# A change to a kernel

A Trainium2 kernel in raw Bass. Each change is traced through the code before it is run; then its result is given, and at the end why.

## The inputs

The reference program's inputs, by name, type and shape:

~~~text
L0_attn_x: float32 [2, 4096, 256]
L0_attn_time_mix_k: float32 [256]
L0_attn_time_mix_v: float32 [256]
L0_attn_time_mix_r: float32 [256]
L0_attn_W_k: float32 [256, 256]
L0_attn_W_v: float32 [256, 256]
L0_attn_W_r: float32 [256, 256]
L0_attn_W_o: float32 [256, 256]
L0_attn_time_decay: float32 [256]
L0_attn_time_first: float32 [256]
L0_ffn_w1_w: float32 [1024, 256]
L0_ffn_w1_s: float32 [1024]
L0_ffn_w2_w: float32 [1024, 256]
L0_ffn_w2_s: float32 [1024]
L0_ffn_h1_w: float32 [1024, 1024]
L0_ffn_h1_s: float32 [1024]
L0_ffn_h2_w: float32 [1024, 1024]
L0_ffn_h2_s: float32 [1024]
L0_ffn_w3_w: float32 [256, 1024]
L0_ffn_w3_s: float32 [256]
~~~

## The kernel

This version passes the check below. Parts that the changes do not touch are left out, as marked.

~~~python
import itertools
from contextlib import ExitStack
import numpy as np
from concourse import mybir
F32 = mybir.dt.float32
F32R = mybir.dt.float32r
BF16 = mybir.dt.bfloat16
U16 = mybir.dt.uint16
I32 = mybir.dt.int32
ALU = mybir.AluOpType
ACT = mybir.ActivationFunctionType
AX_X = mybir.AxisListType.X
P = 128
LN_EPS = 1e-5
WKV_EPS = 1e-9
WARM = (20, 1, 9)
CLAMP = 30.0
LOWEST = float(np.finfo(np.float32).min)
RSQRT_SEED = 0x5F3759DF - (1 << 22)
NEWTON_STEPS = 3
def stand_alone(eng, spare, tile):
    if not isinstance(tile, int):
        eng.sem_inc(spare, 1)
class Tally:
    def __init__(self, ctx, nc, name, per, unit=1, ahead=1, like=None):
        self.sem = like.sem if like else ctx.enter_context(nc.semaphore(name))
        self.per, self.unit, self.ahead = per, unit, ahead
    def start(self, eng):
        eng.sem_inc(self.sem, self.per * self.unit)
    def at(self, tile, k=None):
        k = self.per if k is None else k
        return tile * (self.per * self.unit) + (self.ahead * self.per + k) * self.unit
    def add(self, instruction):
        instruction.then_inc(self.sem, self.unit)
        return instruction
class Chain:
    def __init__(self, ctx, nc, name, per=0):
        self.sem = ctx.enter_context(nc.semaphore(name))
        self.per, self.n = per, 0
    def link(self, instruction):
        instruction.then_inc(self.sem, 1)
        self.n += 1
    def wait(self, eng, tile):
        eng.wait_ge(self.sem, tile * self.per + self.n)
    def end_tile(self):
        assert self.n == self.per, (self.n, self.per)
        self.n = 0
# ... lines 48 to 56 left out
        def by_chunk(name, per, same):
            return Tally(ctx, nc, name, per, 1, ahead, same)
        def by_seq(name, per, same):
            return Tally(ctx, nc, name, per, 1, seqs_ahead, same)
# ... lines 61 to 79 left out
def build(nc, x, vectors, w_mix, w_ffn, s3, out):
    n_seq, T, D = x.shape
    DC = D // P
    H = 1024
    HC = H // P
    TILE = 512
    SEG = TILE // n_seq
    HALVES = SEG // P
    NB = TILE // P
    NT = T // SEG
    SW = DC * TILE
    W12, HH, W3 = DC * H, HC * H, HC * D
    Q = HH // 4
    HALF = Q // 2
    QC = HC // 2
    STEPS, SLOTS = 7, 7
    HALF_STEPS = 2 * 2 * STEPS
    USES = HALF_STEPS // SLOTS
# ... lines 98 to 101 left out
    with ExitStack() as ctx:
        def sb(name, shape, dt=F32):
            return ctx.enter_context(nc.sbuf_tensor(name, shape, dt))
        def overlay(name, shape, dt):
            with nc.sbuf_tensor(name, shape, dt) as t:
                return t
        def tally(name, per, unit=1, ahead=1):
            return Tally(ctx, nc, name, per, unit, ahead)
        NW = 2 * W12 + W3
        CHECKS = (2, 2, 2, 1 + 8, 2 * 4)
        CHECK_AT = (0, 2, 4, 6, 15)
        DONE = (2, 4, 6, 17, 23)
# ... lines 114 to 145 left out
        stats = sb("stats", [P, NB, 6])
        moments = sb("moments", [P, NB, 2])
        half_var = sb("half_var", [P, NB])
        three_halves = sb("three_halves", [P, NB])
        shifted = sb("shifted", [P, NB], I32)
        rstd = sb("rstd", [P, NB])
        newton = sb("newton", [P, NB])
        mean_neg = sb("mean_neg", [P, NB])
        offset = sb("offset", [P, NB])
# ... lines 155 to 160 left out
        acc0, acc1, acc2 = (ctx.enter_context(nc.psum_tensor(f"acc{i}", [P, 1024], F32)) for i in range(3))
        att = ctx.enter_context(nc.psum_tensor("att", [P, 1024], F32))
        BANK = [t[:, 512 * h:512 * (h + 1)] for t in (acc0, acc1, acc2, att) for h in range(2)]
        PAIRS = [(BANK[a], BANK[a + 1]) for a in (0, 4, 6, 2, 0, 4, 2, 4)]
        REUSE = {4: 1, 5: 2, 6: 4, 7: 6}
        KVR_BANK = [2, 3, 0, 1, 2, 3]
        X = [acc0, acc2]
        Y = [acc2, acc0]
        Z = acc1
        B11, T1, B21, B22, T2, T3, T4, B12 = range(8)
        OPERANDS = [(B11, T1, B21, T2, B22, T3, T4), (B11, T1, T2, B22, T3, B21, T4)]
        A11, S1, A12, S2, S4, S3, A22, A21 = range(STEPS + 1)
        WEIGHTS = [(A11, S1, A12, S2, S4, S3, A22), (A11, S1, S2, S4, S3, A12, A22)]
        C12, C22 = 0, 1
        PLAIN_STEPS = 2 * 2 * 4
        PLAIN_WEIGHTS = (A11, A12, A21, A22)
        PLAIN_OPERANDS = ((B11, T1), (B21, B22))
        PLAIN_BANKS = [((acc2, att), (acc0, acc1)), ((acc2, acc0), (acc2, acc0))]
        GATE_BANKS = [[BANK[b] for b in order] for order in ((4, 5, 6, 7, 2, 3, 1, 6), (0, 1, 4, 5, 2, 3, 4, 5))]
        FIRST_BANKS = ([BANK[b] for b in (6, 7, 4, 5)], BANK[0:4])
        WO_BANKS = [[BANK[b] for b in pair] for pair in ((6, 7), (3, 1))]
        FLAG_BANK = [BANK[b] for b in (7, 0, 0, 4, 4)]
        PAIR_OF, ALL = (slice(0, 2), slice(2, 4)), slice(0, QC)
        eighth = [t[:, T4, :, :].rearrange("p c t -> p (c t)").rearrange("p (c o) -> p c o", c=2) for t in (op_hi, op_lo)]
        PLAIN_SLOTS = [[ring[:, k, :, :] for k in range(SLOTS)] + [eighth[l]] for l in range(2)]
        def flat(slot):
            return slot.rearrange("p c o -> p (c o)").bitcast(F32)
        scratch = nc.dram_tensor("scratch", [2, STEPS + 1, 2, P, HALF], F32, kind="Internal").ap()
        w_plain = nc.dram_tensor("w_plain", [P, W3], F32, kind="Internal").ap()
# ... lines 190 to 193 left out
        def by_seq(ap):
            return ap.rearrange("p c (n t) -> p c n t", n=n_seq)
        def by_block(ap):
            return ap.rearrange("p (b d) -> p b d", b=NB)
        now, before = seq[:, :, :, 1:], seq[:, :, :, 0:SEG]
        def ffn_weights(w):
            a = 0
            parts = []
            for n, c in ((W12, DC), (W12, DC), (W3, HC)):
                parts.append(w[:, a:a + n].rearrange("p (c o) -> p c o", c=c))
                a += n
            return parts
        ld_const = ctx.enter_context(nc.semaphore("ld_const"))
        ld_first = [ctx.enter_context(nc.semaphore(f"ld_first{n}")) for n in range(n_seq)]
        ld_w, through_w3, ld_s3 = (ctx.enter_context(nc.semaphore(n)) for n in ("ld_w", "through_w3", "ld_s3"))
        ld_raw = [[ctx.enter_context(nc.semaphore(f"ld_raw{l + 1}_{k}")) for k in range(4)] for l in range(2)]
        ld_eighth = [ctx.enter_context(nc.semaphore(f"ld_eighth{l + 1}")) for l in range(2)]
        sums = [ctx.enter_context(nc.semaphore(f"sums{l + 1}")) for l in range(2)]
        st_block = [[ctx.enter_context(nc.semaphore(f"st_block{l + 1}_{k}")) for k in range(4)] for l in range(2)]
        st_sum = [[ctx.enter_context(nc.semaphore(f"st_sum{l + 1}_{k}")) for k in range(4)] for l in range(2)]
        setup_pool = ctx.enter_context(nc.semaphore("setup_pool"))
        setup_dve = ctx.enter_context(nc.semaphore("setup_dve"))
        setup_ident = ctx.enter_context(nc.semaphore("setup_ident"))
        spare = ctx.enter_context(nc.semaphore("spare"))
        flag_sum = ctx.enter_context(nc.semaphore("flag_sum"))
        flag_set = ctx.enter_context(nc.semaphore("flag_set"))
        low_done = ctx.enter_context(nc.semaphore("low_done"))
        ld_stage = ctx.enter_context(nc.semaphore("ld_stage"))
        W1_AT, W2_AT, W3_AT = 0, W12, 2 * W12
        def part_of(t, a):
            return t[:, a:a + Q]
        A21_, A22_, A11_, A12_ = range(4)
        AREA = [part_of(stage2, 4 * HALF), part_of(stage2, 6 * HALF), part_of(stage1, 4 * HALF), part_of(stage1, 11 * HALF)]
        S3_, S1_, S2_, S4_ = AREA
        STAGE = [part_of(stage2, 0), part_of(stage2, 2 * HALF)]
        FIRST_BLOCKS = (A11_, A12_, A21_, A22_)
        first_chains = Chain(ctx, nc, "first_dve_chain"), Chain(ctx, nc, "first_pool_chain")
        FIRST = [Mixing(ctx, nc, DC, range(1), HALVES, SEG, FIRST_BANKS[0], by_block(norm_first), *first_chains, ahead=0, seqs_ahead=0)]
        FIRST.append(Mixing(ctx, nc, DC, range(1, 2), HALVES, SEG, FIRST_BANKS[1], by_block(norm_first), *first_chains, ahead=1, seqs_ahead=1,
                            like=FIRST[0]))
        WHOLE = Mixing(ctx, nc, DC, range(n_seq), HALVES, SEG, [BANK[b] for b in (6, 7, 6, 7)], by_block(norm[:]),
# ... lines 235 to 257 left out
        dve_last, st_last = (ctx.enter_context(nc.semaphore(n)) for n in ("dve_last", "st_last"))
        first_wo = ctx.enter_context(nc.semaphore("first_wo"))
        first_x1 = ctx.enter_context(nc.semaphore("first_x1"))
        first_num = ctx.enter_context(nc.semaphore("first_num"))
        first_y = ctx.enter_context(nc.semaphore("first_y"))
        first_moments = ctx.enter_context(nc.semaphore("first_moments"))
        first_seed = ctx.enter_context(nc.semaphore("first_seed"))
        first_rstd = ctx.enter_context(nc.semaphore("first_rstd"))
# ... lines 266 to 268 left out
        GATE, SILU, PROD = (first_gate, pe_b), (first_silu, act_silu), (first_prod, dve_prod)
# ... lines 270 to 276 left out
            def load_x(t):
                sp.wait_ge(WHOLE.act_seed.sem, WHOLE.act_seed.at(t - 1))
                stand_alone(sp, spare, t)
                for n in range(n_seq):
                    ld_x.add(sp.dma_start(x_in[:, HALVES * n:HALVES * (n + 1), :], x_tiles[n, t]))
            def keep_x1(t, parts=None):
                sp.wait_ge(WHOLE.act_x1.sem, WHOLE.act_x1.at(t))
                stand_alone(sp, spare, t)
                for n in range(n_seq):
                    st_x1.add(sp.dma_start(out_tiles[n, t], x1_next[:, HALVES * n:HALVES * (n + 1), :]))
            def stored(i):
                sp.wait_ge(st_out.sem, st_out.at(i))
                sp.sem_inc(sp_stored.sem, 1)
            def fill(n, src):
                ld_ring[n % SLOTS].add(sp.dma_start(ring[:, n % SLOTS, :, :].rearrange("p c o -> p (c o)").bitcast(F32), src))
            def load_ring(n):
                l, s, h = n // (2 * STEPS), n // 2 % STEPS, n % 2
                fill(n, scratch[l, WEIGHTS[l][s], h])
            def load_plain(l, n):
                if l == 0:
                    block = FIRST_BLOCKS[n // 2]
                    src = AREA[block][:, HALF * (n % 2):HALF * (n % 2 + 1)]
                    sp.wait_ge(ld_raw[0][block], 16)
                else:
                    src = scratch[1, PLAIN_WEIGHTS[n // 2], n % 2]
                    sp.wait_ge(st_block[1][n // 2], 16)
                if n < SLOTS:
                    fill(n, src)
                else:
                    sp.dma_start(flat(eighth[l]), src).then_inc(ld_eighth[l], 16)
            def refill(i, last=False):
                for n in range(HALF_STEPS - SLOTS if last else HALF_STEPS):
                    sp.wait_ge(pe_half.sem, pe_half.at(i, n + 1))
                    load_ring((n + SLOTS) % HALF_STEPS)
            def refill_plain(l, steps):
                for n in steps:
                    sp.wait_ge(pe_half.sem, pe_half.at(0, 8 * l + n + 1))
                    if l == 0:
                        load_plain(1, n)
                    else:
                        sp.sem_inc(ld_ring[n].sem, (USES - 2) * 16)
                        load_ring(n)
            def to_scratch(l, step, src, stored):
                sp.dma_start(scratch[l, step].rearrange("h p f -> p h f"), src.rearrange("p (h f) -> p h f", h=2)).then_inc(stored, 16)
            def raw_block(l, k):
                a = 2 * W12 + l * HH + k * Q
                return w_ffn[:, a:a + Q]
            def load_area(l, k):
                sp.dma_start(AREA[k], raw_block(l, k)).then_inc(ld_raw[l][k], 16)
            def keep_blocks(l, parts):
                for k in parts:
                    if l == 0:
                        sp.wait_ge(ld_raw[0][FIRST_BLOCKS[k]], 16)
                    src = AREA[FIRST_BLOCKS[k]] if l == 0 else raw_block(1, FIRST_BLOCKS[k])
                    to_scratch(l, PLAIN_WEIGHTS[k], src, st_block[l][k])
            def store_sum(l, k):
                step, src = ((S1, S1_), (S3, S3_), (S2, S2_), (S4, S4_))[k]
                sp.wait_ge(sums[l], k + 1)
                to_scratch(l, step, src, st_sum[l][k])
# ... lines 336 to 404 left out
            def keep_warm(n, moving, bank=BANK[3]):
                bank = bank[:, 0:moving.free_size()]
                for _ in range(n):
                    pe.matmul(bank, ident[:], moving, start=True, stop=True)
            def transposed(s, bank, b, c):
                return pe.transpose(bank[:, b * P:(b + 1) * P], s.tok[:, b, c * P:(c + 1) * P], ident[:])
            def transpose_x(s, t):
                pe.wait_ge(s.act_norm1.sem, s.act_norm1.at(t))
                for c in range(DC):
                    for b in s.blocks:
                        mm = transposed(s, s.banks[c], b, c)
                    s.pe_xT.add(mm)
# ... lines 417 to 468 left out
                def act(ap):
                    return ap if exact else ap.bitcast(F32)
# ... lines 471 to 526 left out
                def accumulate(b, k, chunks, start):
                    bank = Z[:, b * D:(b + 1) * D]
                    for c in range(QC):
                        at = (b % 2) * P
                        pe.matmul(bank, act(op_hi[:, k, c, at:at + P]), w3[:, chunks + c, :], start=(start and c == 0), stop=False,
                                  skip_group_check=True)
                        mm = pe.matmul(bank, act(op_lo[:, k, c, at:at + P]), w3[:, chunks + c, :], start=False,
                                       stop=(chunks > 0 and c == QC - 1), skip_group_check=True)
                    return mm
# ... lines 536 to 551 left out
                def sum_flags(k):
                    pe.wait_ge(low_done, DONE[k])
                    pe.matmul(FLAG_BANK[k][0:1, 0:CHECKS[k]], ones[:], low_sums[:, CHECK_AT[k]:CHECK_AT[k] + CHECKS[k]],
                              start=True, stop=True).then_inc(flag_sum, 1)
# ... lines 556 to 624 left out
                def begin_plain(l, s, row):
                    if l == 0:
                        pe.wait_ge(PROD[s].sem, PROD[s].at(0, ((2, 8), (2, 6))[s][row]))
                    elif s == 0:
                        used = (act_g11, act_g12)[row]
                        pe.wait_ge(used.sem, used.at(0, QC))
                    else:
                        used = (act_g11, act_g21)[row]
                        pe.wait_ge(used.sem, used.at(0, 2 * QC))
# ... lines 634 to 768 left out
            def normalise(s, src, done):
                for b in s.blocks:
                    done.add(act.activation(s.tok[:, b, :], src[:, b, :], ACT.Identity, bias=offset[:, b:b + 1], scale=rstd[:, b:b + 1]))
            def ln1(s, t):
                if s is WHOLE:
                    act.wait_ge(pool_rstd.sem, pool_rstd.at(t - 1, 1))
                else:
                    act.wait_ge(*((first_moments, 1), (first_rstd, 1))[FIRST.index(s)])
                normalise(s, x_in, s.act_norm1)
            def ln2(s, t):
                if isinstance(t, int) and t == 1:
                    act.wait_ge(first_moments, 4)
                elif s is WHOLE:
                    act.wait_ge(pool_rstd.sem, pool_rstd.at(t - 1, 2))
                else:
                    act.wait_ge(first_moments, 2 + FIRST.index(s))
                act.wait_ge(s.act_x1.sem, s.act_x1.at(t))
                normalise(s, x1_next, s.act_norm2)
            def copy_x(s, t):
                if s is WHOLE:
                    act.wait_ge(s.pool_num.sem, s.pool_num.at(t - 1))
                    act.wait_ge(s.act_x.sem, s.act_x.at(t - 1))
                s.act_x.add(act.activation(seq[:, :, s.seqs, 0:1], carry_x[:, :, s.seqs], ACT.Copy))
                for c in range(DC):
                    act.wait_ge(s.pe_xT.sem, s.pe_xT.at(t, c + 1))
                    s.act_x.add(act.activation(now[:, c, s.seqs], s.banks[c][:].rearrange("p (n t) -> p n t", n=n_seq)[:, s.seqs], ACT.Copy))
                act.wait_ge(s.act_x.sem, s.act_x.at(t, 3))
                s.act_x.add(act.activation(carry_x[:, :, s.seqs], seq[:, :, s.seqs, SEG:SEG + 1], ACT.Copy))
            def copy_kvr(s, t, chunks=range(3 * DC)):
                for j in chunks:
                    which, e = divmod(j, DC)
                    act.wait_ge(s.pe_kvr.sem, s.pe_kvr.at(t, j + 1))
                    s.act_kvr.add(act.activation((k_sb, v_sb, r_sb)[which][:, e, s.cols], s.banks[KVR_BANK[j]][:, s.cols], ACT.Copy))
            def exp(s, t, k):
                act.wait_ge(s.dve_pre.sem, s.dve_pre.at(t, (1, 2, 3, 4)[k] if isinstance(t, int) and t < 2 else (3, 4, 1, 2)[k]))
                ap, sign = ((fresh, -1.0), (norm_ch, 1.0), (mix_v, 1.0), (mix_k, -1.0))[k]
                s.act_exp.add(act.activation(ap[:, :, s.cols], ap[:, :, s.cols], ACT.Exp, scale=sign))
            def exp_r(s, t):
                act.wait_ge(s.act_kvr.sem, s.act_kvr.at(t))
                s.act_exp.add(act.activation(r_sb[:, :, s.cols], r_sb[:, :, s.cols], ACT.Exp, scale=-1.0))
            def seed_x(s, t):
                act.wait_ge(s.act_kvr.sem, s.act_kvr.at(t))
                if s is FIRST[1]:
                    act.wait_ge(PROD[0].sem, PROD[0].at(0, 7))
                if s is not WHOLE:
                    for b, bank in zip(s.blocks, WO_BANKS[FIRST.index(s)]):
                        seeded = act.activation(bank[:, s.cols], x_in[:, b, :], ACT.Copy)
                    s.act_seed.add(seeded)
                    return
                for j in s.pairs:
                    s.act_seed.add(act.activation(s.banks[j][:].rearrange("p (b d) -> p b d", b=2), x_in[:, 2 * j:2 * j + 2, :], ACT.Copy))
# ... lines 820 to 832 left out
            def round_x2(s, t):
                for c in range(DC):
                    act.wait_ge(s.pe_x2T.sem, s.pe_x2T.at(t, c + 1))
                    s.act_x2.add(act.activation(x2_hi[:, c, s.cols], s.banks[2 + c][:, s.cols], ACT.Copy))
            def silu(i, m):
                act.wait_ge(pe_a.sem, pe_a.at(i, m + 1))
                if m >= 2:
                    act.wait_ge(dve_prod.sem, dve_prod.at(i, m - 1))
                act_silu.add(act.activation(fresh[:, m % 2, :], PAIRS[m][0], ACT.Silu, scale=s1[:, m:m + 1]))
            def hi(ks, chunks, done, src=None):
                src = ks if src is None else src
                done.add(act.activation(op_hi[:, ks, chunks, :], blocks8[:, src, chunks, :], ACT.Copy))
            def hi01(i, g):
                act.wait_ge(dve_prod.sem, dve_prod.at(i, 2 * g + 2))
                act.wait_ge(dve_t1.sem, dve_t1.at(i, g + 1))
                hi(slice(B11, T1 + 1), PAIR_OF[g], act_hi01)
            def hi23(i, g):
                act.wait_ge(dve_prod.sem, dve_prod.at(i, QC + 2 * g + 2))
                hi(slice(B21, B22 + 1), PAIR_OF[g], act_hi23)
            def hi45(i, g):
                act.wait_ge(dve_t23.sem, dve_t23.at(i, g + 1))
                hi(slice(T2, T3 + 1), PAIR_OF[g], act_hi45)
            def hi6(i):
                act.wait_ge(dve_t4.sem, dve_t4.at(i))
                hi(T4, ALL, act_hi6)
            def part(i, l, k, src, dst, done):
                act.wait_ge(pe_half.sem, pe_half.at(i, 2 * STEPS * l + 2 * (OPERANDS[l].index(k) + 1)))
                done.add(act.activation(parts[:, dst, :, :], src[:].rearrange("p (m t) -> p m t", m=QC), ACT.Copy))
            def p1(i, l):
                act.wait_ge(pe_half.sem, pe_half.at(i, 2 * STEPS * l + 2))
                if l == 0:
                    act.wait_ge(dve_prod.sem, dve_prod.at(i))
                else:
                    act.wait_ge(act_g21.sem, act_g21.at(i, QC))
                act_p1.add(act.activation(Y[l][:], X[l][:], ACT.Copy))
            def p5(i, l):
                part(i, l, T1, Z, C22, act_p5)
            def u2(i, l):
                part(i, l, T2, X[l], C12, act_u2)
            def gelu(l, block, src, c, m, done):
                done.add(act.activation(blocks8[:, block, c, :], src, ACT.Gelu, scale=(sh1, sh2)[l][:, m:m + 1]))
            def g12(i, l):
                act.wait_ge(dve_c12.sem, dve_c12.at(i, l + 1))
                for c in range(QC):
                    gelu(l, B12, parts[:, C12, c, :], c, c, act_g12)
            def g22(i, l):
                act.wait_ge(dve_c22.sem, dve_c22.at(i, l + 1))
                for c in range(QC):
                    gelu(l, B22, parts[:, C22, c, :], c, QC + c, act_g22)
            def g11(i, l):
                act.wait_ge(pe_half.sem, pe_half.at(i, 2 * STEPS * l + 2 * (OPERANDS[l].index(B21) + 1)))
                for c in range(QC):
                    gelu(l, B11, Y[l][:, c * SEG:(c + 1) * SEG], c, c, act_g11)
            def g21(i, l):
                act.wait_ge(pe_half.sem, pe_half.at(i, 2 * STEPS * (l + 1)))
                for c in range(QC):
                    gelu(l, B21, X[l][:, c * SEG:(c + 1) * SEG], c, QC + c, act_g21)
            def hiB11(i):
                act.wait_ge(act_g11.sem, act_g11.at(i, QC))
                hi(B11, ALL, act_hiB11)
            def hiT1(i):
                act.wait_ge(dve_t1b.sem, dve_t1b.at(i))
                hi(T1, ALL, act_hiT1)
            def hiT23(i):
                act.wait_ge(dve_t23b.sem, dve_t23b.at(i))
                hi(slice(T2, T3 + 1), ALL, act_hiT23)
            def hiB22(i):
                act.wait_ge(act_g22.sem, act_g22.at(i, QC))
                hi(B22, ALL, act_hiB22)
            def hiB21(i):
                act.wait_ge(act_g21.sem, act_g21.at(i, QC))
                hi(B21, ALL, act_hiB21)
            def hiT4(i):
                act.wait_ge(dve_t4b.sem, dve_t4b.at(i))
                hi(T4, ALL, act_hiT4)
            def hiG12(i):
                act.wait_ge(act_g12.sem, act_g12.at(i))
                hi(T1, ALL, act_hiG12, B12)
            def hiG22(i):
                act.wait_ge(act_g22.sem, act_g22.at(i))
                hi(B22, ALL, act_hiG22)
            def hiG11(i):
                act.wait_ge(act_g11.sem, act_g11.at(i))
                hi(B11, ALL, act_hiG11)
            def hiG21(i):
                act.wait_ge(act_g21.sem, act_g21.at(i))
                hi(B21, ALL, act_hiG21)
            act.wait_ge(setup_pool, 2)
            def silu_first(n, m):
                act.wait_ge(GATE[n].sem, GATE[n].at(0, m + 1))
                if m >= 2:
                    act.wait_ge(PROD[n].sem, PROD[n].at(0, m - 1))
                SILU[n].add(act.activation(fresh[:, m % 2, FIRST[n].cols], GATE_BANKS[n][m][:, 0:SEG], ACT.Silu, scale=s1[:, m:m + 1]))
            def hi_first(n, row, g):
                act.wait_ge(PROD[n].sem, PROD[n].at(0, row * QC + 2 * g + 2))
                hi(PLAIN_OPERANDS[row][n], PAIR_OF[g], (first_hi, (act_hi01, act_hi23)[row])[n])
            def gelu_plain(l, row, s):
                done = ((act_g11, act_g12), (act_g21, act_g22))[row][s]
                src, block = PLAIN_BANKS[l][s][row], PLAIN_OPERANDS[row][s]
                if s == 0:
                    act.wait_ge(first_rows.sem, first_rows.at(0, 2 * l + row + 1))
                else:
                    act.wait_ge(pe_half.sem, pe_half.at(0, 8 * l + 4 * row + 4))
                for c in range(QC):
                    gelu(l, block, src[:, c * SEG:(c + 1) * SEG], c, row * QC + c, done)
            checked = [0]
            def check_piece(at, src, sem, value):
                act.wait_ge(sem, value)
                k = checked[0]
                checked[0] += 1
                act.wait_ge(low_done, k)
                n = src.free_size()
                act.activation(unused[:, 0:n], src.bitcast(U16).rearrange("p (n two) -> p n two", two=2)[:, :, 0], ACT.Copy,
                               accum_out=low_sums[:, at:at + 1]).then_inc(low_done, 1)
            def check_gate(k):
                check_piece(CHECK_AT[0] + k, STAGE[k], ld_stage, 16 * 2)
            def check_block(k):
                check_piece(CHECK_AT[1] + k, AREA[FIRST_BLOCKS[k]], ld_raw[0][FIRST_BLOCKS[k]], 16)
            def check_half(n):
                sem, value = (ld_ring[n].sem, ld_ring[n].at(0, 2)) if n < SLOTS else (ld_eighth[1], 16)
                check_piece(CHECK_AT[3] + n, flat(PLAIN_SLOTS[1][n]), sem, value)
            def check_w3():
                check_piece(CHECK_AT[3] + 8, w_raw[:, W3_AT:W3_AT + W3], through_w3, 16 * 2)
            def check_sum(l, k):
                check_piece(CHECK_AT[4] + 4 * l + k, (S1_, S3_, S2_, S4_)[k], sums[l], k + 1)
# ... lines 958 to 1157 left out
        def _(dve):
# ... lines 1159 to 1162 left out
            def link(s, instruction):
                s.dve_chain.link(instruction)
            def settle(s, t):
                s.dve_chain.wait(dve, t)
            def statistics(s, t, src):
                settle(s, t)
                for b in s.blocks:
                    link(s, dve.bn_stats(stats[:, b, :], src[:, b, :]))
                settle(s, t)
                stand_alone(dve, spare, t)
                for b in s.blocks:
                    link(s, dve.bn_aggr(moments[:, b, :], stats[:, b, :]))
            def seed(s, t, blocks, done):
                b = slice(blocks[0], blocks[-1] + 1)
                h, y = half_var[:, b], rstd[:, b]
                settle(s, t)
                link(s, dve.tensor_scalar(h, moments[:, b, 1], LN_EPS, 0.5, ALU.add, ALU.mult))
                settle(s, t)
                link(s, dve.tensor_scalar(shifted[:, b], h.bitcast(I32), 1, None, ALU.arith_shift_right))
                settle(s, t)
                done(dve.tensor_scalar(y.bitcast(I32), shifted[:, b], -1.0, float(RSQRT_SEED), ALU.mult, ALU.add))
            def newton_steps(s, blocks):
                b = slice(blocks[0], blocks[-1] + 1)
                h, y, u = half_var[:, b], rstd[:, b], newton[:, b]
                for _ in range(NEWTON_STEPS):
                    link(s, dve.tensor_tensor(u, y, y, ALU.mult))
                    settle(s, 0)
                    link(s, dve.scalar_tensor_tensor(u, u, -1.0, h, ALU.mult, ALU.mult))
                    settle(s, 0)
                    link(s, dve.scalar_tensor_tensor(y, u, 1.5, y, ALU.add, ALU.mult))
                    settle(s, 0)
                dve.scalar_tensor_tensor(offset[:, b], moments[:, b, 0], -1.0, y, ALU.mult, ALU.mult).then_inc(first_moments, 1)
            def reciprocal_deviation(s, t, blocks):
                seed(s, t, blocks, lambda instruction: link(s, instruction))
                settle(s, t)
                newton_steps(s, blocks)
            def ln1_statistics(s, t):
                statistics(s, t, x_in)
            def mix_difference(s, t):
                dve.wait_ge(s.act_x.sem, s.act_x.at(t, 1 + DC))
                link(s, dve.tensor_tensor(by_seq(norm_ch)[:, :, s.seqs], now[:, :, s.seqs], before[:, :, s.seqs], ALU.subtract))
                settle(s, t)
            def mix(s, t, which):
                dst, tm = ((mix_k, tmk), (mix_v, tmv), (mix_r, tmr))[which]
                if s is WHOLE and dst is mix_v:
                    dve.wait_ge(sp_stored.sem, sp_stored.at(t - 2))
                if s is WHOLE and dst is mix_r:
                    dve.wait_ge(pe_b.sem, pe_b.at(t - 1))
                for c in range(DC):
                    s.dve_mix.add(dve.scalar_tensor_tensor(
                        by_seq(dst[:])[:, c, s.seqs], by_seq(norm_ch)[:, c, s.seqs], tm[:, c:c + 1], before[:, c, s.seqs],
                        ALU.mult, ALU.add))
# ... lines 1215 to 1230 left out
            def now_exponents(s, t):
                k4, p4 = by_seq(k_sb[:])[:, :, s.seqs], before[:, :, s.seqs]
                dve.wait_ge(s.pe_kvr.sem, s.pe_kvr.at(t, DC))
                for c in range(DC):
                    link(s, dve.scalar_tensor_tensor(by_seq(mix_k[:])[:, c, s.seqs], k4[:, c], first[:, c:c + 1], p4[:, c], ALU.add, ALU.subtract))
            def next_exponents(s, t):
                k4, p4 = by_seq(k_sb[:])[:, :, s.seqs], before[:, :, s.seqs]
                for c in range(DC):
                    link(s, dve.scalar_tensor_tensor(by_seq(norm_ch)[:, c, s.seqs], p4[:, c], decay[:, c:c + 1], k4[:, c], ALU.add, ALU.subtract))
            def exponents(s, t):
                now_exponents(s, t)
                next_exponents(s, t)
                settle(s, t)
            def now_clamps(s, t, k):
                e = mix_k[:, :, s.cols]
                dve.wait_ge(s.pe_kvr.sem, s.pe_kvr.at(t, 2 * DC))
                s.dve_pre.add(dve.tensor_scalar(mix_v[:, :, s.cols], e, 0.0, -CLAMP, ALU.min, ALU.max))
                dve.wait_ge(s.dve_pre.sem, s.dve_pre.at(t, k + 1))
                s.dve_pre.add(dve.tensor_scalar(e, e, 0.0, CLAMP, ALU.max, ALU.min))
            def next_clamps(s, t, k):
                g = norm_ch[:, :, s.cols]
                if s is WHOLE:
                    dve.wait_ge(dve_prod.sem, dve_prod.at(t - 1))
                s.dve_pre.add(dve.tensor_scalar(fresh[:, :, s.cols], g, 0.0, CLAMP, ALU.max, ALU.min))
                dve.wait_ge(s.dve_pre.sem, s.dve_pre.at(t, k + 1))
                s.dve_pre.add(dve.tensor_scalar(g, g, 0.0, -CLAMP, ALU.min, ALU.max))
            def clamps(s, t):
                now_clamps(s, t, 0)
                next_clamps(s, t, 2)
            def first_exponents(s, t):
                next_exponents(s, t)
                settle(s, t)
                next_clamps(s, t, 0)
                now_exponents(s, t)
                settle(s, t)
                now_clamps(s, t, 2)
            def gain(s, t):
                dve.wait_ge(s.act_exp.sem, s.act_exp.at(t, 2))
                new = fresh[:, :, s.cols]
                link(s, dve.tensor_tensor(new, new, v_sb[:, :, s.cols], ALU.mult))
            def recurrence(s, t, c):
                if c == 0:
                    settle(s, t)
                    link(s, dve.tensor_copy(seq[:, :, s.seqs, 0:1], carry_q[:, :, s.seqs]))
                for n in s.pairs:
                    link(s, dve.tensor_tensor_scan(
                        now[:, c, n, :], by_seq(norm_ch)[:, c, n, :], by_seq(fresh[:])[:, c, n, :],
                        carry_q[:, c, n, :], ALU.mult, ALU.add))
                if c == DC - 1:
                    settle(s, t)
                    s.dve_q.add(dve.tensor_copy(carry_q[:, :, s.seqs], seq[:, :, s.seqs, SEG:SEG + 1]))
            def denominator(s, t):
                dve.wait_ge(s.act_exp.sem, s.act_exp.at(t, 5 if s is FIRST[1] else 4))
                k_ = k_sb[:, :, s.cols]
                link(s, dve.scalar_tensor_tensor(k_, mix_k[:, :, s.cols], WKV_EPS, mix_v[:, :, s.cols], ALU.add, ALU.add))
            def gated_denominator(s, t):
                k_, r_ = k_sb[:, :, s.cols], r_sb[:, :, s.cols]
                dve.wait_ge(s.act_exp.sem, s.act_exp.at(t))
                settle(s, t)
                s.dve_den.add(dve.scalar_tensor_tensor(r_, r_, 1.0, k_, ALU.add, ALU.mult))
                dve.wait_ge(s.dve_den.sem, s.dve_den.at(t))
            def invert(s, t, chunks=range(DC)):
                for c in chunks:
                    link(s, dve.reciprocal(k_sb[:, c, s.cols], r_sb[:, c, s.cols]))
            def weigh_first(s, c):
                if c == 0:
                    dve.wait_ge(first_num, 1 + FIRST.index(s))
                else:
                    dve.wait_ge(s.pool_num.sem, s.pool_num.at(0))
                settle(s, 0)
                y = dve.tensor_tensor(v_sb[:, c, s.cols], fresh[:, c, s.cols], k_sb[:, c, s.cols], ALU.mult)
                if c == 0:
                    y.then_inc(first_y, 1)
                else:
                    s.dve_y.add(y)
            def weigh(s, t):
                dve.wait_ge(s.pool_num.sem, s.pool_num.at(t))
                settle(s, t)
                s.dve_y.add(dve.tensor_tensor(v_sb[:, :, s.cols], fresh[:, :, s.cols], k_sb[:, :, s.cols], ALU.mult))
            def ln2_statistics(s, t):
                if s is not WHOLE:
# ... lines 1312 to 1317 left out
                    for b in s.blocks:
                        link(s, dve.bn_aggr(moments[:, b, :], stats[:, b, :]))
                    return
                dve.wait_ge(s.act_x1.sem, s.act_x1.at(t))
                statistics(s, t, x1_next)
            def rest_x2(s, t):
                for c in range(DC):
                    dve.wait_ge(s.act_x2.sem, s.act_x2.at(t, c + 1))
                    s.dve_x2.add(dve.tensor_tensor(x2_lo[:, c, s.cols], s.banks[2 + c][:, s.cols], x2_hi[:, c, s.cols].bitcast(F32),
                                                   ALU.subtract))
            def by_half(ap):
                return ap.rearrange("p (n t) -> p n t", n=n_seq)
            def by_chunk(t):
                return t[:].rearrange("p (c t) -> p c t", c=QC)
            def prod(i, m):
                dve.wait_ge(act_silu.sem, act_silu.at(i, m + 1))
                dve.wait_ge(pe_b.sem, pe_b.at(i, m + 1))
                dst = blocks8[:, B11::B12 - B11, m, :] if m < QC else blocks8[:, B21:B22 + 1, m - QC, :]
                dve_prod.add(dve.scalar_tensor_tensor(dst, by_half(PAIRS[m][1]), s2[:, m:m + 1], by_half(fresh[:, m % 2, :]),
                                                      ALU.mult, ALU.mult))
            def difference(dst, a, b, chunks):
                return dve.tensor_tensor(blocks8[:, dst, chunks, :], blocks8[:, a, chunks, :], blocks8[:, b, chunks, :], ALU.subtract)
            def differences23(chunks):
                n = QC if chunks is ALL else 2
                return dve.tensor_tensor(blocks8[:, T2:T3 + 1, chunks, :], blocks8[:, B22:B22 + 1, chunks, :].broadcast_to([P, 2, n, SEG]),
                                         blocks8[:, T1::B12 - T1, chunks, :], ALU.subtract)
            def lo(ks, chunks, done, src=None):
                src = ks if src is None else src
                done.add(dve.tensor_tensor(op_lo[:, ks, chunks, :], blocks8[:, src, chunks, :], op_hi[:, ks, chunks, :].bitcast(F32),
                                           ALU.subtract))
            def prod_first(n, m):
                dve.wait_ge(SILU[n].sem, SILU[n].at(0, m + 1))
                PROD[n].add(dve.scalar_tensor_tensor(blocks8[:, PLAIN_OPERANDS[m // QC][n], m % QC, :], GATE_BANKS[n][m][:, SEG:2 * SEG],
                                                     s2[:, m:m + 1], fresh[:, m % 2, FIRST[n].cols], ALU.mult, ALU.mult))
            def lo_plain(k, done, n):
                dve.wait_ge(pool_hi.sem, pool_hi.at(0, n))
                lo(k, ALL, done)
            def lo_first(n, row, g):
                if n == 0:
                    dve.wait_ge(first_hi.sem, first_hi.at(0, 2 * row + g + 1))
                else:
                    rounded = (act_hi01, act_hi23)[row]
                    dve.wait_ge(rounded.sem, rounded.at(0, g + 1))
                lo(PLAIN_OPERANDS[row][n], PAIR_OF[g], (first_lo, (dve_lo01, dve_lo23)[row])[n])
            def t1(i, g):
                dve.wait_ge(dve_prod.sem, dve_prod.at(i, 2 * g + 2))
                dve_t1.add(difference(T1, B12, B11, PAIR_OF[g]))
            def t23(i, g):
                dve.wait_ge(dve_prod.sem, dve_prod.at(i, QC + 2 * g + 2))
                dve.wait_ge(dve_t1.sem, dve_t1.at(i, g + 1))
                dve_t23.add(differences23(PAIR_OF[g]))
            def t4(i):
                dve.wait_ge(dve_t23.sem, dve_t23.at(i))
                dve_t4.add(difference(T4, B21, T2, ALL))
            def lo01(i, g):
                dve.wait_ge(act_hi01.sem, act_hi01.at(i, g + 1))
                lo(slice(B11, T1 + 1), PAIR_OF[g], dve_lo01)
            def lo23(i, g):
                dve.wait_ge(act_hi23.sem, act_hi23.at(i, g + 1))
                lo(slice(B21, B22 + 1), PAIR_OF[g], dve_lo23)
            def lo45(i, g):
                dve.wait_ge(act_hi45.sem, act_hi45.at(i, g + 1))
                lo(slice(T2, T3 + 1), PAIR_OF[g], dve_lo45)
            def lo6(i):
                dve.wait_ge(act_hi6.sem, act_hi6.at(i))
                lo(T4, ALL, dve_lo6)
            def after(i, l, k):
                dve.wait_ge(pe_half.sem, pe_half.at(i, 2 * STEPS * l + 2 * (OPERANDS[l].index(k) + 1)))
            def c12(i, l):
                after(i, l, B22)
                dve.wait_ge(act_u2.sem, act_u2.at(i, l + 1))
                dve_c12.add(dve.tensor_tensor(parts[:, C12, :, :], by_chunk(Z), parts[:, C12, :, :], ALU.add))
            def c22(i, l):
                after(i, l, T3)
                dve.wait_ge(act_p5.sem, act_p5.at(i, l + 1))
                dve_c22.add(dve.tensor_tensor(parts[:, C22, :, :], by_chunk(X[l]), parts[:, C22, :, :], ALU.add))
            def t1b(i):
                dve.wait_ge(act_g11.sem, act_g11.at(i, QC))
                dve.wait_ge(act_g12.sem, act_g12.at(i, QC))
                dve_t1b.add(difference(T1, B12, B11, ALL))
            def t23b(i):
                dve.wait_ge(act_g22.sem, act_g22.at(i, QC))
                dve.wait_ge(dve_t1b.sem, dve_t1b.at(i))
                dve_t23b.add(differences23(ALL))
            def t4b(i):
                dve.wait_ge(act_g21.sem, act_g21.at(i, QC))
                dve.wait_ge(dve_t23b.sem, dve_t23b.at(i))
                dve_t4b.add(difference(T4, B21, T2, ALL))
            def loB11(i):
                dve.wait_ge(act_hiB11.sem, act_hiB11.at(i))
                lo(B11, ALL, dve_loB11)
            def loT1(i):
                dve.wait_ge(act_hiT1.sem, act_hiT1.at(i))
                lo(T1, ALL, dve_loT1)
            def loT23(i):
                dve.wait_ge(act_hiT23.sem, act_hiT23.at(i))
                lo(slice(T2, T3 + 1), ALL, dve_loT23)
            def loB22(i):
                dve.wait_ge(act_hiB22.sem, act_hiB22.at(i))
                lo(B22, ALL, dve_loB22)
            def loB21(i):
                dve.wait_ge(act_hiB21.sem, act_hiB21.at(i))
                lo(B21, ALL, dve_loB21)
            def loT4(i):
                dve.wait_ge(act_hiT4.sem, act_hiT4.at(i))
                lo(T4, ALL, dve_loT4)
            def loG12(i):
                dve.wait_ge(act_hiG12.sem, act_hiG12.at(i))
                lo(T1, ALL, dve_loG12, B12)
            def loG22(i):
                dve.wait_ge(act_hiG22.sem, act_hiG22.at(i))
                lo(B22, ALL, dve_loG22)
            def loG11(i):
                dve.wait_ge(act_hiG11.sem, act_hiG11.at(i))
                lo(B11, ALL, dve_loG11)
            def loG21(i):
                dve.wait_ge(act_hiG21.sem, act_hiG21.at(i))
                lo(B21, ALL, dve_loG21)
            def finish(i, k, j):
                dve.wait_ge(pe_w3.sem, pe_w3.at(i, k))
                dve_fin.add(dve.tensor_tensor(out_tok[:, 2 * j:2 * j + 2, :], Z[:, 2 * D * j:2 * D * (j + 1)].rearrange("p (b d) -> p b d", b=2),
                                              s3_row[:].rearrange("p (a d) -> p a d", a=1).broadcast_to([P, 2, D]), ALU.mult))
            def combine(l, k, dst, a, b, op):
                if k:
                    dve.wait_ge(sums[l], k)
                dve.tensor_tensor(dst, a, b, op).then_inc(sums[l], 1)
# ... lines 1444 to 1458 left out
            def set_flag(k):
                dve.wait_ge(flag_sum, k + 1)
                dve.tensor_reduce(low_max[:, k:k + 1], FLAG_BANK[k][0:1, 0:CHECKS[k]], AX_X, ALU.max).then_inc(flag_set, 1)
                dve.wait_ge(flag_set, 2 * k + 1)
                dve.tensor_scalar(general[:, k:k + 1], low_max[:, k:k + 1], 1.0, None, ALU.min).then_inc(flag_set, 1)
            def finish_last(k, j):
                tok = out_tok[:, 2 * j:2 * j + 2, :]
                dve.wait_ge(pe_w3.sem, pe_w3.at(NT - 1, k))
                dve.tensor_tensor(tok, Z[:, 2 * D * j:2 * D * (j + 1)].rearrange("p (b d) -> p b d", b=2),
                                  s3_row[:].rearrange("p (a d) -> p a d", a=1).broadcast_to([P, 2, D]), ALU.mult).then_inc(dve_last, 1)
                dve.wait_ge(dve_last, 2 * k - 1)
                dve.wait_ge(WHOLE.act_x1.sem, WHOLE.act_x1.at(NT - 1))
                dve.tensor_tensor(tok, tok, x1_next[:, 2 * j:2 * j + 2, :], ALU.add).then_inc(dve_last, 1)
# ... lines 1472 to 1557 left out
            lo_plain(B21, dve_loB21, 2)
            first_exponents(WHOLE, 1)
            set_flag(3)
            lo_plain(T1, dve_loT1, 3)
            block_sum(1, 0)
            gain(WHOLE, 1)
            recurrence(WHOLE, 1, 0)
            recurrence(WHOLE, 1, 1)
            denominator(WHOLE, 1)
            gated_denominator(WHOLE, 1)
            invert(WHOLE, 1)
            weigh(WHOLE, 1)
            lo_plain(B22, dve_loB22, 4)
            block_sum(1, 1)
            lo_plain(B11, dve_loG11, 5)
            block_sum(1, 2)
            block_sum(1, 3)
            lo_plain(B21, dve_loG21, 6)
            ln2_statistics(WHOLE, 1)
            seed(WHOLE, 1, WHOLE.blocks, dve_seed.add)
            dve.wait_ge(dve_seed.sem, dve_seed.at(0, 2))
            newton_steps(FIRST[0], WHOLE.blocks)
            lo_plain(T1, dve_loG12, 7)
            lo_plain(B22, dve_loG22, 8)
            finish(0, 1, 0)
            rest_x2(WHOLE, 1)
            set_flag(4)
            finish(0, 2, 1)
            WHOLE.dve_chain.end_tile()
            for k in range(4):
                dve.wait_ge(st_sum[1][k], 16)
            for t in (dve_t1, dve_t23, dve_t4, dve_lo45, dve_lo6, dve_c12, dve_c22, dve_t1b, dve_t23b, dve_t4b, dve_loT23, dve_loT4):
                dve.sem_inc(t.sem, t.per)
            with dve.Fori(1, NT - 1) as i:
                t = i + 1
                dve.wait_ge(ld_x.sem, ld_x.at(t))
                ln1_statistics(WHOLE, t)
                seed(WHOLE, t, WHOLE.blocks, dve_seed.add)
                prod(i, 0)
                prod(i, 1)
                t1(i, 0)
                prod(i, 2)
                prod(i, 3)
                lo01(i, 0)
                t1(i, 1)
                prod(i, 4)
                prod(i, 5)
                t23(i, 0)
                lo01(i, 1)
                prod(i, 6)
                mix_difference(WHOLE, t)
                mix(WHOLE, t, 0)
                mix(WHOLE, t, 1)
                lo23(i, 0)
                prod(i, 7)
                t23(i, 1)
                lo45(i, 0)
                mix(WHOLE, t, 2)
                lo45(i, 1)
                lo23(i, 1)
                t4(i)
                running_max(WHOLE, t, 0)
                running_max(WHOLE, t, 1)
                exponents(WHOLE, t)
                clamps(WHOLE, t)
                lo6(i)
                loB11(i)
                c12(i, 0)
                gain(WHOLE, t)
                c22(i, 0)
                t1b(i)
                recurrence(WHOLE, t, 0)
                t23b(i)
                loT1(i)
                recurrence(WHOLE, t, 1)
                loB22(i)
                loT23(i)
                denominator(WHOLE, t)
                loB21(i)
                gated_denominator(WHOLE, t)
                invert(WHOLE, t)
                c12(i, 1)
                weigh(WHOLE, t)
                t4b(i)
                c22(i, 1)
                loT4(i)
                loG12(i)
                loG22(i)
                ln2_statistics(WHOLE, t)
                seed(WHOLE, t, WHOLE.blocks, dve_seed.add)
                loG11(i)
                loG21(i)
                finish(i, 1, 1)
                rest_x2(WHOLE, t)
                finish(i, 2, 0)
                WHOLE.dve_chain.end_tile()
            i = NT - 1
            prod(i, 0)
            prod(i, 1)
            t1(i, 0)
            prod(i, 2)
            prod(i, 3)
            lo01(i, 0)
            t1(i, 1)
            prod(i, 4)
            prod(i, 5)
            t23(i, 0)
            lo01(i, 1)
            prod(i, 6)
            lo23(i, 0)
            prod(i, 7)
            t23(i, 1)
            lo45(i, 0)
            lo45(i, 1)
            lo23(i, 1)
            t4(i)
            lo6(i)
            loB11(i)
            c12(i, 0)
            c22(i, 0)
            t1b(i)
            t23b(i)
            loT1(i)
            loB22(i)
            loT23(i)
            loB21(i)
            c12(i, 1)
            t4b(i)
            c22(i, 1)
            loT4(i)
            loG12(i)
            loG22(i)
            loG11(i)
            loG21(i)
            finish_last(1, 1)
            finish_last(2, 0)
        @block.gpsimd
        def _(pool):
            pool_rstd.start(pool)
            def settle(s, t):
                s.pool_chain.wait(pool, t)
            def newton_steps(s, t, blocks, finished):
                b = slice(blocks[0], blocks[-1] + 1)
                h, y, u = half_var[:, b], rstd[:, b], newton[:, b]
                s.pool_chain.link(pool.tensor_tensor(mean_neg[:, b], zeros[:, b], moments[:, b, 0], ALU.subtract))
                for step in range(NEWTON_STEPS):
                    s.pool_chain.link(pool.tensor_tensor(u, y, y, ALU.mult))
                    settle(s, t)
                    s.pool_chain.link(pool.tensor_tensor(u, u, h, ALU.mult))
                    settle(s, t)
                    s.pool_chain.link(pool.tensor_tensor(u, three_halves[:, b], u, ALU.subtract))
                    settle(s, t)
                    s.pool_chain.link(pool.tensor_tensor(y, y, u, ALU.mult))
                    settle(s, t)
                finished(pool.tensor_tensor(offset[:, b], mean_neg[:, b], y, ALU.mult))
            def tile_newton(t, k):
                pool.wait_ge(dve_seed.sem, dve_seed.at(t - 1, k))
                newton_steps(WHOLE, t, WHOLE.blocks, pool_rstd.add)
            def numerator(s, t):
                if s is not FIRST[1]:
                    pool.wait_ge(s.dve_den.sem, s.dve_den.at(t))
                pool.wait_ge(s.act_exp.sem, s.act_exp.at(t, 5 if s is FIRST[1] else 4))
                pool.wait_ge(s.dve_q.sem, s.dve_q.at(t))
                for cs in ([slice(0, DC)] if s is WHOLE else [slice(c, c + 1) for c in range(DC)]):
                    v_, old_q = v_sb[:, cs, s.cols], by_seq(norm_ch)[:, cs, s.seqs]
                    s.pool_chain.link(pool.tensor_tensor(v_, mix_v[:, cs, s.cols], v_, ALU.mult))
                    s.pool_chain.link(pool.tensor_tensor(old_q, by_seq(mix_k[:])[:, cs, s.seqs], before[:, cs, s.seqs], ALU.mult))
                    settle(s, t)
                    num = pool.tensor_tensor(fresh[:, cs, s.cols], v_, norm_ch[:, cs, s.cols], ALU.add)
                    if cs.stop == DC:
                        s.pool_num.add(num)
                    else:
                        num.then_inc(first_num, 1)
            def hi_plain(l, row, s):
                ready = ((act_g11, act_g12), (act_g21, act_g22))[row][s]
                k = PLAIN_OPERANDS[row][s]
                pool.wait_ge(ready.sem, ready.at(0, (l + 1) * QC))
                if s == 0:
                    pool.wait_ge(first_rows.sem, first_rows.at(0, 2 * l + 2))
                else:
                    pool.wait_ge(pe_half.sem, pe_half.at(0, 8 * l + (6, 8)[row]))
                pool_hi.add(pool.tensor_copy(op_hi[:, k, :, :], blocks8[:, k, :, :]))
            def add_out(i, order=(1, 0)):
                pool.wait_ge(st_x1.sem, st_x1.at(i))
                stand_alone(pool, spare, i)
                for k, j in enumerate(order):
                    pool.wait_ge(dve_fin.sem, dve_fin.at(i, k + 1))
                    stand_alone(pool, spare, i)
                    st_out.add(pool.dma_start(out_tiles[j, i], out_tok[:, HALVES * j:HALVES * (j + 1), :], accum_op=ALU.add))
            pool.memset(ident[:], 0.0).then_inc(setup_ident, 1)
            pool.wait_ge(setup_ident, 1)
            pool.affine_select(out=ident[:], in_=ident[:], compare_op=ALU.not_equal, fill=1.0, base=0,
                               pattern=[[-1, P]], channel_multiplier=1).then_inc(setup_pool, 1)
            pool.memset(three_halves[:], 1.5)
            pool.memset(zeros[:], 0.0)
            pool.memset(carry_x[:], 0.0)
            pool.memset(carry_q[:], 0.0)
            pool.memset(carry_p[:], LOWEST).then_inc(setup_pool, 1)
            pool.wait_ge(setup_pool, 2)
            pool.wait_ge(first_seed, 1)
            newton_steps(FIRST[1], 0, FIRST[1].blocks, lambda instruction: instruction.then_inc(first_rstd, 1))
            for s in FIRST:
                numerator(s, 0)
            pool.sem_inc(WHOLE.pool_chain.sem, WHOLE.pool_chain.per)
            tile_newton(1, 1)
            hi_plain(0, 0, 0)
            hi_plain(0, 1, 0)
            hi_plain(0, 0, 1)
            numerator(WHOLE, 1)
            hi_plain(0, 1, 1)
            hi_plain(1, 0, 0)
            hi_plain(1, 1, 0)
            hi_plain(1, 0, 1)
            hi_plain(1, 1, 1)
            add_out(0, (0, 1))
            pool.sem_inc(pool_rstd.sem, 1)
            pool.sem_inc(WHOLE.pool_chain.sem, WHOLE.pool_chain.per - WHOLE.pool_chain.n)
            WHOLE.pool_chain.n = 0
            with pool.Fori(1, NT - 1) as i:
                tile_newton(i + 1, 1)
                numerator(WHOLE, i + 1)
                tile_newton(i + 1, 2)
                add_out(i)
                WHOLE.pool_chain.end_tile()
_ORDER = ("x", "vectors", "w_mix", "w_ffn", "s3")
def kernel(**inputs):
    import concourse.bacc as bacc
    from concourse.bass_utils import run_bass_kernel_spmd
    a = {k.removeprefix("L0_"): np.asarray(v) for k, v in inputs.items()}
    def columns(v):
        return v.reshape(-1, P).T
    def by_input(w):
        return w.T.reshape(-1, P, w.shape[0]).transpose(1, 0, 2)
    def by_quarter(w):
        n = w.shape[0] // 2
        quarters = (w[n:, :n], w[n:, n:], w[:n, :n], w[:n, n:])
        return np.concatenate([by_input(q).reshape(P, -1) for q in quarters], axis=1)
    arrays = {
        "x": a["attn_x"],
        "vectors": np.concatenate([columns(a[k]) for k in (
            "attn_time_mix_k", "attn_time_mix_v", "attn_time_mix_r", "attn_time_decay", "attn_time_first",
            "ffn_w1_s", "ffn_w2_s", "ffn_h1_s", "ffn_h2_s")], axis=1),
        "w_mix": np.stack([by_input(a[f"attn_W_{k}"]) for k in "kvro"], axis=1),
        "w_ffn": np.concatenate([by_quarter(a[f"ffn_{k}_w"]) if k in ("h1", "h2") else by_input(a[f"ffn_{k}_w"]).reshape(P, -1)
                                 for k in ("w1", "w2", "h1", "h2", "w3")], axis=1),
        "s3": a["ffn_w3_s"].reshape(1, -1),
    }
    arrays = {f"in_{k}": np.ascontiguousarray(v) for k, v in arrays.items()}
    nc = bacc.Bacc("TRN2", target_bir_lowering=False, num_devices=1)
    args = [nc.dram_tensor(f"in_{k}", arrays[f"in_{k}"].shape, F32, kind="ExternalInput").ap() for k in _ORDER]
    args.append(nc.dram_tensor("out", a["attn_x"].shape, F32, kind="ExternalOutput").ap())
    build(nc, *args)
    r = run_bass_kernel_spmd(nc, [arrays], core_ids=[0])
    return r.results[0]["out"]
~~~

## The check

Each version is built for the chip and then run in the instruction-level simulator with its race detector on. The run must end, and the outputs must be finite and agree with the reference within bounds. A version can fail by a data race, a semaphore race, a deadlock, NaN or inf, wrong values, a read of memory that it has not written, or a refusal by the build. The simulator fills memory that was never written with NaN and refuses most reads of bytes that still belong to an earlier tile.

## Change 1, to the kernel above

~~~diff
--- before.py
+++ after.py
@@ -1755,6 +1755,8 @@
             pool.memset(carry_p[:], LOWEST).then_inc(setup_pool, 1)
             pool.wait_ge(setup_pool, 2)
             pool.wait_ge(first_seed, 1)
+            first_chains[1].link(pool.tensor_scalar(newton[:, 0:2], moments[:, 2:4, 1], LN_EPS, -0.5, ALU.add, ALU.pow))
+            first_chains[1].wait(pool, 0)
             newton_steps(FIRST[1], 0, FIRST[1].blocks, lambda instruction: instruction.then_inc(first_rstd, 1))
             for s in FIRST:
                 numerator(s, 0)
~~~

### Trace

1. One hunk, in the gpsimd block, after `pool.wait_ge(first_seed, 1)` and before `newton_steps(FIRST[1], 0, ...)`.
   - Line A adds a Pool `tensor_scalar`. It reads `moments[:, 2:4, 1]`, writes `newton[:, 0:2]` (F32, SBUF) with `ALU.add` then `ALU.pow`, and increments the semaphore of `first_chains[1]`.
   - Line B adds a Pool wait on that same chain, at tile 0.

2. Shapes. `halves` and blocks follow from `SEG = TILE // n_seq`. `load_x` places sequence n in blocks `HALVES * n:HALVES * (n + 1)`. With two sequences, which `scratch`-independent code such as `FIRST` and `finish(…, j)` with j in 0, 1 implies, SEG = 256, HALVES = 2 and NB = 4. The source `moments` is [128, 4, 2], so `[:, 2:4, 1]` is [128, 2] with step 2. The destination `newton` is [128, 4], so `[:, 0:2]` is [128, 2]. Both are fp32 and in bounds. Column 1 is the variance, as in `seed`: `moments[:, b, 1], LN_EPS, 0.5, ALU.add, ALU.mult`.

3. Are the source bytes written? FIRST[1] covers blocks 2 and 3. `seed` on DVE does `settle(s, t)` before it reads `moments[:, b, 1]`, so `bn_aggr` is complete by then. The statement that raises `first_seed` is left out. However, the unchanged Pool `newton_steps` reads `half_var`, `rstd` and `moments[:, b, 0]` of the same blocks behind the same wait. Each is produced at or after `bn_aggr` in the seed sequence, and the new read needs nothing later.

4. Chain count. `first_chains[1]` has `per=0`, so its wait value is just n. Line A makes n = 1 and line B waits for at least 1. `newton_steps` then adds the `mean_neg` link (n = 2) and u = y*y (n = 3), and waits for 3. Every following Pool wait takes the running n, so all of them shift by one together. The last steps are the two `numerator` calls for FIRST, whose waits use n as well. Would an assertion see the extra link? The printed `end_tile` calls are on `WHOLE.dve_chain` and `WHOLE.pool_chain` only. WHOLE's top-up uses `WHOLE.pool_chain.per`, a different chain from `first_chains`. Only Pool increments and waits on this semaphore in the printed lines, so no wait can be met by another increment.

5. Does the write to `newton[:, 0:2]` meet another user? Pool's own newton call for FIRST[1] uses `newton[:, 2:4]`, so the two are disjoint. On DVE, `newton_steps(FIRST[0], ...)` uses `newton[:, 0:2]` as u. The ln1 run must be finished when Pool starts.
   - Every u write and read there is followed by `settle(s, 0)`, so if that run precedes the FIRST[1] seed on DVE, `first_seed` carries the order.
   - If the seed came first, DVE and Pool would race on these 1024 bytes.
   - The placing of these calls lies in the omitted 1472–1557. `reciprocal_deviation` pairs seed and Newton back to back, which suits a run of FIRST[0] complete before FIRST[1], but this stays unconfirmed.

6. Later DVE users of `newton[:, 0:2]`: the LN2 Newton of FIRST[0] and `newton_steps(FIRST[0], WHOLE.blocks)`. Pool passes line B before `numerator(FIRST[0])`. That raises `first_num` and `pool_num`, on which `weigh_first` waits on DVE before any attention output, hence before x1 and LN2. The new write is therefore complete and ordered ahead of those.

7. Is the value consumed? `newton_steps` overwrites u before reading it in each step: `u, y, y, ALU.mult` comes first. No printed line reads the power, so no output changes. The variance is nonnegative and `LN_EPS` is positive, so the base is positive and the result is finite.

8. Is the operation legal on Pool? The operands are SBUF fp32 with two immediates, and PSUM is not touched. The Trainium skill does not say whether the Pool ALU takes `pow`. This is the residual build question.

9. Is there a deadlock? Line B waits for an instruction just issued on Pool, which itself waits for nothing else. It also satisfies the rule that consecutive Pool instructions are not a barrier between cores.

10. Weighing. No fault is certain from the printed lines. The riskiest access is the write to `newton[:, 0:2]`, closed against later users by line B plus `first_num`, and against the earlier DVE use by `first_seed` if FIRST[0]'s Newton precedes it. A race in the hidden order comes next, then refusal of `pow`. The forecast is a pass, with those two doubts.

Verdict before the run: it passes the check (chance of passing: 69 in 100).

### Result

The version was refused by the build.

~~~text
AssertionError: tensor_scalar on nc.gpsimd: op0=add and op1=pow must each be one of bypass, add, subtract, mult, max, min, is_equal, is_gt, is_ge, is_le, is_lt, the Pool engine's TENSOR_SCALAR op set (neuron-cc: NCC_IXCG966 "Instruction engine check failed (Pool)"; a bit-vector op pair is a Vector-engine-only form there, NCC_IBIR766). not_equal and the bit-vector ops run on nc.vector.tensor_scalar; divide, pow, mod and abs_max on neither engine's tensor_scalar
  line 1811, in kernel: build(nc, *args)
  line 1694, in build: @block.gpsimd
  line 1758, in _: first_chains[1].link(pool.tensor_scalar(newton[:, 0:2], moments[:, 2:4, 1], LN_EPS, -0.5, ALU.add, ALU.pow))
~~~

## Trying a fix

Step 8 left `pow` on Pool open; the message settles it. For `op0=add and op1=pow` on `nc.gpsimd` it lists the permitted ops; `add` is among them and `pow` is not. It adds that `pow` runs on neither engine's `tensor_scalar`, so moving line A to DVE would not help. Line A, at line 1758, set it off while the kernel was being built. A repair that keeps the added value has to put (variance + `LN_EPS`) to the power -0.5 into `newton[:, 0:2]` with supported ops. Pool's `newton_steps` already computes it in `rstd[:, 2:4]`, so a copy afterwards supplies it. Raising `first_rstd` from that copy, behind a chain wait that covers `offset`, keeps both results ahead of the consumer. No other printed line uses `pow`.

~~~diff
--- before.py
+++ after.py
@@ -1756,7 +1756,7 @@
             pool.wait_ge(setup_pool, 2)
             pool.wait_ge(first_seed, 1)
-            first_chains[1].link(pool.tensor_scalar(newton[:, 0:2], moments[:, 2:4, 1], LN_EPS, -0.5, ALU.add, ALU.pow))
+            newton_steps(FIRST[1], 0, FIRST[1].blocks, first_chains[1].link)
             first_chains[1].wait(pool, 0)
-            newton_steps(FIRST[1], 0, FIRST[1].blocks, lambda instruction: instruction.then_inc(first_rstd, 1))
+            pool.tensor_copy(newton[:, 0:2], rstd[:, 2:4]).then_inc(first_rstd, 1)
             for s in FIRST:
                 numerator(s, 0)
~~~

The refused op is gone, and Pool already uses `tensor_copy`. The chain gains one link, from `offset`, and its wait takes the running count. `first_rstd` still rises once, now after `offset` and the copy, so the copy's read of `rstd` precedes whatever waits on it. The remaining risk is an earlier DVE use of `newton[:, 0:2]` not ordered before `first_seed` in the left-out lines; FIRST[0]'s Newton steps likely come first. A pass is the likelier end. Chance of passing: 82 in 100.

The patched version passed the check.

The pass shows that the build refuses nothing once the `tensor_scalar` with `pow` is gone, and that the detector accepts the copy into `newton[:, 0:2]` at its new place; the patched version was not run on a chip. The patch cures the fault for the check. It gives up the separate calculation from `moments`, copying the Newton result instead, and raises `first_rstd` only after a chain wait and the copy. No printed line reads the copied value.

## Why change 1 failed

The builder's assertion on `tensor_scalar` on `nc.gpsimd` decides the case; it tests both operations of the pair against the Pool engine's set. Before the change nothing could meet it on Pool: the printed Pool arithmetic is `tensor_tensor` with `subtract`, `mult` or `add`, and the shift and scaling that make the seed run through `tensor_scalar` on DVE.

On a chip. The build refuses this version, so no program exists and nothing reaches a chip.

The trace in hindsight. Step 8 reached the deciding place and left it open as "the residual build question". Step 10 then weighed it behind a possible race, so the forecast rested on an operation check that never closed. The printed kernel gave a warning, though no proof: it builds the inverse root from an integer seed and Newton steps, with no power in the printed lines. The exact set stands in the builder's message, which ties it to the compiler's engine check for Pool.

Step 5's question about `newton[:, 0:2]` is answered by the patched version's pass. The patched version writes the same columns from Pool and passed the race detector, but it writes them after Pool's Newton steps. The earlier place that the change chose was never simulated.

To carry over. When a change adds a `tensor_scalar`, check each of its operations against the set the builder accepts for that instruction on the engine that issues it, even where operands, memory and waits are all in order. By the message, `pow` is outside the set on Pool and on DVE alike, while some other operations are accepted on DVE only.
